# A change to a kernel

A Trainium2 kernel in raw Bass. Each change is traced through the code before it is run; then its result is given, and at the end why.

## The inputs

From the reference program:

~~~python
kernel_name = 'mk_gnn_preln_d4_gnn_r16_37f8c3'
~~~

The reference program's inputs, by name, type and shape:

~~~text
x: float32 [3125, 64]
src: int32 [103125]
dst: int32 [103125]
edge_attr_32: float32 [103125, 32]
edge_attr_64: float32 [103125, 64]
edge_weight: float32 [103125]
edge_weight_n2: float32 [103125]
L0_gnn_W: float32 [64, 64]
L0_gnn_b: float32 [64]
L0_gnn_deg_coeff: float32 [2]
L0_gnn_coeff_param: float32 [3]
L0_gnn_scale_param: float32 [1]
L1_gnn_We: float32 [32, 64]
L1_gnn_be: float32 [64]
L1_gnn_W1: float32 [64, 64]
L1_gnn_b1: float32 [64]
L1_gnn_W2: float32 [64, 64]
L1_gnn_b2: float32 [64]
L1_gnn_eps_gin: float32 []
L1_gnn_gamma: float32 [64]
L1_gnn_beta: float32 [64]
L2_gnn_node_ln_w: float32 [64]
L2_gnn_node_ln_b: float32 [64]
L2_gnn_node_W: float32 [32, 64]
L2_gnn_node_b: float32 [32]
L2_gnn_edge_ln_w: float32 [64]
L2_gnn_edge_ln_b: float32 [64]
L2_gnn_edge_W: float32 [32, 64]
L2_gnn_edge_b: float32 [32]
L2_gnn_red_ln_w: float32 [64]
L2_gnn_red_ln_b: float32 [64]
L2_gnn_red_W: float32 [64, 64]
L2_gnn_red_b: float32 [64]
L3_gnn_W_l: float32 [64, 384]
L3_gnn_W_r: float32 [64, 384]
L3_gnn_att: float32 [6, 64]
L3_gnn_bias: float32 [64]
~~~

## The kernel

This version passes the check below. Parts that the changes do not touch are left out, as marked.

~~~python
import numpy as np
from contextlib import ExitStack, contextmanager
import concourse.bass as bass
from concourse import mybir
F32 = mybir.dt.float32
I32 = mybir.dt.int32
ALU = mybir.AluOpType
ACT = mybir.ActivationFunctionType
AX = mybir.AxisListType.X
DVE = mybir.EngineType.DVE
SP = mybir.EngineType.SP
P = 128
N = 3125
E = 103125
D = 64
# ... lines 16 to 18 left out
TILES = BATCHES * B
PAIRS = BATCHES // 2
NB = -(-(N + P) // P)
NPAD = NB * P
TABLES = B
SROWS = NPAD + P
H = 6
HP = H // 2
# ... lines 27 to 30 left out
class Ctx:
# ... lines 32 to 35 left out
    def sb(self, name, shape, dtype=F32):
        return self.stack.enter_context(self.nc.sbuf_tensor(self.phase + name, shape, dtype))
    def ps(self, name, shape, dtype=F32):
        return self.stack.enter_context(self.nc.psum_tensor(self.phase + name, shape, dtype))
    def sem(self, name):
        self.used.append(self.nc.alloc_semaphore(self.phase + name))
        return self.used[-1]
    def sems(self, *names):
        return [self.sem(n) for n in names]
# ... lines 45 to 54 left out
class Chain:
    def __init__(self, engine, sem):
        self.engine, self.sem, self.count = engine, sem, 0
    def __call__(self, ins):
        self.count += 1
        ins.then_inc(self.sem, 1)
        self.engine.wait_ge(self.sem, self.count)
# ... lines 62 to 71 left out
def wait_past(engine, sem, value):
    if not isinstance(value, int) or value > 0:
        engine.wait_ge(sem, value)
def over(ap, n):
    return ap.unsqueeze(2).to_broadcast([ap.shape[0], ap.shape[1], n])
def rows_over(ap, n):
    return ap.unsqueeze(1).to_broadcast([ap.shape[0], n, ap.shape[1]])
def tiles3(ap, a=B):
# ... lines 80 to 89 stand in the diff
        base_i = c.sb("base_i", [P, TILES], I32)
        za, zb, zc = c.sb("za", [P, TILES]), c.sb("zb", [P, TILES]), c.sb("zc", [P, TILES])
        small = c.sb("small", [P, 16])
# ... lines 93 to 99 stand in the diff
            (k.W0[0:D, :], ins["W0"]), (k.W0[D:D + 1, :], ins["b0"]),
            (k.deg_coeff[:, :], ins["deg_coeff"].partition_broadcast(P)),
            (k.coeff[:, :], ins["coeff_param"].partition_broadcast(P)),
            (k.scale[:, :], ins["scale_param"].partition_broadcast(P)),
            (k.eps_gin[:, :], ins["eps_gin"].partition_broadcast(P)),
            (k.We[:, :], ins["We"]), (k.be[:, :], ins["be"].partition_broadcast(P)),
            (k.W1[:, :], ins["W1"]), (k.b1[:, :], ins["b1"]),
            (k.W2[0:D, :], ins["W2"]), (k.W2[D:D + 1, :], ins["b2"]),
            (k.gamma[:, :], ins["gamma"].partition_broadcast(P)),
            (k.beta[:, :], ins["beta"].partition_broadcast(P)),
            (k.nlw[:, :], ins["nlw"].partition_broadcast(P)),
            (k.nlb[:, :], ins["nlb"].partition_broadcast(P)),
            (k.nW[0:D, :], ins["nWT"]), (k.nW[D:D + 1, :], ins["nb"]),
            (k.elw[:, :], ins["elw"]), (k.elb[:, :], ins["elb"]),
            (k.eW[:, :], ins["eWT"]), (k.eb[:, :], ins["eb"].partition_broadcast(P)),
            (k.rlw[:, :], ins["rlw"]), (k.rlb[:, :], ins["rlb"]),
            (k.rlw_row[:, :], ins["rlw_r"].partition_broadcast(P)),
            (k.rlb_row[:, :], ins["rlb_r"].partition_broadcast(P)),
            (k.rW[0:D, :], ins["rWT"]), (k.rW[D:D + 1, :], ins["rb"]),
            (k.rb[:, :], ins["rb_v"].partition_broadcast(P)),
            (Wlr[0:D, :], ins["Wl"]), (Wlr[D:P, :], ins["Wr"]),
            (att_row[:, :], ins["att_r"].partition_broadcast(P)),
            (k.bias3[:, :], ins["bias"].partition_broadcast(P)),
        ]
        for j in range(HP):
            for o in range(2):
                loads.append((k.Wl_h[o * D:(o + 1) * D, j, :],
                              ins["Wl"][:, (2 * j + o) * D:(2 * j + o + 1) * D]))
# ... lines 128 to 140 stand in the diff
                step = Chain(pool, pool_s)
                exact = dict(allow_small_or_imprecise_dtypes=True)
                pool.iota(k.row0[:, :], pattern=[[1, P]], base=0, channel_multiplier=0, **exact)
                pool.iota(k.row1[:, :], pattern=[[1, P]], base=1, channel_multiplier=0, **exact)
                pool.iota(k.col0[:, :], pattern=[[0, 1]], base=0, channel_multiplier=1, **exact)
                pool.iota(k.col1[:, :], pattern=[[0, 1]], base=1, channel_multiplier=1, **exact)
                step(pool.iota(k.spare_row[:, :], pattern=[[0, 1]], base=NPAD, channel_multiplier=1,
# ... lines 148 to 153 stand in the diff
                act.wait_ge(act_s, 2)
                act.activation(zc[:, :], zb[:, :], ACT.Exp, scale=-1.0).then_inc(act_s, 1)
                act.activation(small[:, 2:3], small[:, 1:2], ACT.Exp, scale=-1.0).then_inc(act_s, 1)
                act.activation(k.coeff_e[:, :], k.coeff_d[:, :], ACT.Exp).then_inc(act_s, 1)
                act.wait_ge(act_s, 5)
                act.activation(zb[:, :], zc[:, :], ACT.Ln, bias=1.0).then_inc(soft_ready, 1)
                act.activation(small[:, 3:4], small[:, 2:3], ACT.Ln, bias=1.0).then_inc(soft_ready, 1)
# ... lines 161 to 167 stand in the diff
                dve.memset(k.zero_o2[:, :], 0)
                dve.memset(k.hT[D:D + 1, :], 1.0)
                step(dve.memset(k.coeff_s[:, :], 0.0))
                dve.wait_ge(loaded, 16 * len(loads))
                dve.wait_ge(pool_s, 1)
# ... lines 173 to 179 left out
                step(dve.tensor_tensor(k.ident[:, :], k.row0[:, :],
                                       k.col0[:, :].to_broadcast([P, P]), ALU.is_equal))
                step(dve.tensor_scalar(k.center[:, :], k.ident[0:D, 0:D], -1.0 / D, None, ALU.add))
# ... lines 183 to 186 left out
                dve.tensor_scalar(za[:, :], w2[:, :], k.deg_coeff[:, 0:1], k.deg_coeff[:, 1:2],
                                  ALU.mult, ALU.add).then_inc(z_ready, 1)
                step(dve.tensor_tensor(dst_f[:, :], k.src_f[:, :], dst_f[:, :], ALU.not_equal))
                step(dve.tensor_tensor(w1[:, :], w1[:, :], dst_f[:, :], ALU.mult))
                dve.wait_ge(soft_ready, 2)
# ... lines 192 to 214 left out
        with nc.psum_tensor("fold", [P, 512], F32) as fold, nc.Block() as block:
            @block.tensor
            def _(pe):
                pe.matmul(fold[0:D, 0:HALF], k.center[:, :], k.eWw[:, :], start=True, stop=True)
                pe.matmul(fold[0:D, 64:64 + D], k.center[:, :], k.rWw[:, :], start=True, stop=True)
                pe.matmul(fold[:, 128:128 + HALF], k.elb_col[:, :], k.eW[:, :],
                          start=True, stop=True)
                pe.matmul(fold[:, 192:192 + D], k.rlb_col[:, :], k.rW[0:D, :],
                          start=True, stop=True).then_inc(done, 1)
            @block.vector
            def _(dve):
                dve.wait_ge(done, 1)
                dve.tensor_copy(k.eR[:, 0:HALF], fold[0:D, 0:HALF])
                dve.tensor_copy(k.eR[:, HALF:HALF + D], k.center[:, :])
                dve.tensor_copy(k.rR[:, 0:D], fold[0:D, 64:64 + D])
# ... lines 230 to 235 stand in the diff
        self.var_ready, self.std_ready = c.sems("variance_ready", "std_ready")
        self.stat = c.sb("stat", [P, 4, NB])
        self.n_dve = self.n_act = 0
# ... lines 239 to 254 left out
def transposed(pe, k, ps, src, rows=P):
    for b in range(NB):
        last = pe.transpose(ps[0:D, b * P:(b + 1) * P], src[:, b, :], k.ident[:, :])
    return last
def node0(nc, k):
    with Ctx(nc, "node0_") as c:
        step_s, h_ready, hT_ready, hTs_ready, wh_ready, nsq_ready, nrm_ready, row_ready, stored = c.sems(
            "dve_step", "h_ready", "hT_in_psum", "hT_ready", "wh_in_psum", "norm_square_ready",
            "norm_ready", "rows_ready", "table_stored")
        norm = Norm(c, k)
        nsq = c.sb("nsq", [P, NB])
        ps = c.ps("node_ps", [P, 4096])
        with nc.Block() as block:
            @block.scalar
            def _(act):
                norm.act(act)
                act.wait_ge(nsq_ready, 1)
                act.activation(k.wh[:, :, D], nsq[:, :], ACT.Sqrt).then_inc(nrm_ready, 1)
            @block.vector
            def _(dve):
                step = Chain(dve, step_s)
                norm.dve(dve, step, k.h[:, :, :], k.x[:, :, :], k.t1[:, :, :])
                dve.tensor_scalar(k.h[:, :, :], k.h[:, :, :], 0.0, None, ALU.max).then_inc(h_ready, 1)
                dve.wait_ge(hT_ready, 1)
                dve.tensor_copy(k.hT[0:D, :], ps[0:D, 0:NPAD]).then_inc(hTs_ready, 1)
                dve.wait_ge(wh_ready, 1)
                step(dve.tensor_copy(k.wh[:, :, 0:D], tiles3(ps[:, 0:NB * D], NB)))
                step(dve.tensor_tensor(k.t1[:, :, :], k.wh[:, :, 0:D], k.wh[:, :, 0:D], ALU.mult))
                dve.tensor_reduce(nsq[:, :], k.t1[:, :, :], AX, ALU.add).then_inc(nsq_ready, 1)
            @block.tensor
            def _(pe):
                pe.wait_ge(h_ready, 1)
                transposed(pe, k, ps, k.h).then_inc(hT_ready, 1)
                pe.wait_ge(hTs_ready, 1)
                for b in range(NB):
                    last = pe.matmul(ps[:, b * D:(b + 1) * D], k.hT[:, b * P:(b + 1) * P],
                                     k.W0[:, :], start=True, stop=True)
                last.then_inc(wh_ready, 1)
# ... lines 293 to 300 stand in the diff
        got = [c.sem(f"partial_loaded{i}") for i in range(TABLES)]
        norm = Norm(c, k)
        part = [c.sb(f"partial{i}", [P, NB, D]) for i in range(4)]
        with nc.Block() as block:
            @block.sync
            def _(sp):
                for i in range(TABLES):
# ... lines 308 to 317 stand in the diff
                norm.act(act)
            @block.vector
            def _(dve):
                step = Chain(dve, step_s)
                step(dve.tensor_scalar(k.t1[:, :, :], k.wh[:, :, 0:D], k.coeff_s[:, 2:3], None, ALU.mult))
                for i in range(TABLES):
                    dve.wait_ge(got[i], 16)
                    step(dve.tensor_tensor(k.t1[:, :, :], k.t1[:, :, :], part[i % 4][:, :, :], ALU.add))
                step(dve.tensor_tensor(k.x[:, :, :], k.x[:, :, :], k.t1[:, :, :], ALU.add))
                norm.dve(dve, step, k.h[:, :, :], k.x[:, :, :], k.t1[:, :, :])
                step(dve.tensor_scalar(k.h[:, :, :], k.h[:, :, :], 0.0, None, ALU.max))
                dve.tensor_tensor(k.t1[:, :, :], k.h[:, :, :], rows_over(k.be[:, :], NB),
                                  ALU.add).then_inc(hb_ready, 1)
                for acc in k.acc:
                    dve.memset(acc, 0.0)
def node2(nc, k):
    with Ctx(nc, "node2_") as c:
        (step_s, hT_ready, gin_ready, m1_ready, r_ready, m2_ready, h_ready, zT_ready, zTs_ready,
         n_ready, l_ready, lT_ready, lTs_ready, e_ready, hn_ready, stored) = c.sems(
            "dve_step", "hT_in_psum", "gin_ready", "mlp1_in_psum", "mlp1_ready", "mlp2_in_psum",
# ... lines 338 to 340 left out
        ps = c.ps("node_ps", [P, 4096])
        chunks = [(o, min(512, NPAD - o)) for o in range(0, NPAD, 512)]
        with nc.Block() as block:
            @block.tensor
            def _(pe):
# ... lines 346 to 352 stand in the diff
                for b in range(NB):
                    last = pe.matmul(ps[:, b * D:(b + 1) * D], k.hT[:, b * P:(b + 1) * P],
                                     k.W2[:, :], start=True, stop=True)
# ... lines 356 to 359 left out
                for b in range(NB):
# ... lines 361 to 366 left out
                for b in range(NB):
                    last = pe.matmul(ps[:, b * D:(b + 1) * D], k.hT[:, b * P:(b + 1) * P],
                                     k.rW[:, :], start=True, stop=True)
                last.then_inc(e_ready, 1)
            @block.scalar
            def _(act):
                act.wait_ge(m1_ready, 1)
                act.activation(k.hT[0:D, :], ps[0:D, 0:NPAD], ACT.Relu, bias=k.b1[:, :]).then_inc(r_ready, 1)
                for _ in range(4):
                    norm.act(act)
            @block.vector
            def _(dve):
                step = Chain(dve, step_s)
# ... lines 380 to 387 stand in the diff
                step(dve.scalar_tensor_tensor(k.t1[:, :, :], k.t1[:, :, :], 0.2, k.t1[:, :, :],
                                              ALU.mult, ALU.max))
                norm.dve(dve, step, k.t2[:, :, :], k.t1[:, :, :], k.h[:, :, :])
                step(dve.tensor_tensor(k.t2[:, :, :], k.t2[:, :, :], rows_over(k.gamma[:, :], NB), ALU.mult))
                step(dve.tensor_tensor(k.t2[:, :, :], k.t2[:, :, :], rows_over(k.beta[:, :], NB), ALU.add))
                step(dve.tensor_tensor(k.x[:, :, :], k.x[:, :, :], k.t2[:, :, :], ALU.add))
                norm.dve(dve, step, k.h[:, :, :], k.x[:, :, :], k.t1[:, :, :])
                step(dve.tensor_scalar(k.h[:, :, :], k.h[:, :, :], 0.0, None, ALU.max))
                norm.dve(dve, step, k.t2[:, :, :], k.h[:, :, :], k.t1[:, :, :])
                step(dve.tensor_tensor(k.t2[:, :, :], k.t2[:, :, :], rows_over(k.nlw[:, :], NB), ALU.mult))
                dve.tensor_tensor(k.t2[:, :, :], k.t2[:, :, :], rows_over(k.nlb[:, :], NB),
                                  ALU.add).then_inc(h_ready, 1)
                dve.wait_ge(zT_ready, 1)
                dve.tensor_copy(k.hT[0:D, :], ps[0:D, 0:NPAD]).then_inc(zTs_ready, 1)
                dve.wait_ge(n_ready, 1)
                step(dve.memset(k.wh[:, :, HALF:D], 0.0))
                step(dve.tensor_copy(k.wh[:, :, 0:HALF], m2[:, :, 0:HALF]))
                dve.scalar_tensor_tensor(k.wh[:, :, 0:HALF], k.wh[:, :, 0:HALF], 0.01,
                                         k.wh[:, :, 0:HALF], ALU.mult, ALU.max).then_inc(hn_ready, 1)
                dve.wait_ge(hn_ready, 1)
                norm.dve(dve, step, k.t2[:, :, :], k.wh[:, :, 0:D], k.t1[:, :, :])
                step(dve.tensor_tensor(k.t2[:, :, :], k.t2[:, :, :], rows_over(k.rlw_row[:, :], NB), ALU.mult))
                dve.tensor_tensor(k.t2[:, :, :], k.t2[:, :, :], rows_over(k.rlb_row[:, :], NB),
                                  ALU.add).then_inc(l_ready, 1)
                dve.wait_ge(lT_ready, 1)
                dve.tensor_copy(k.hT[0:D, :], ps[0:D, 0:NPAD]).then_inc(lTs_ready, 1)
                for acc in k.acc:
                    dve.memset(acc, 0.0)
                dve.wait_ge(e_ready, 1)
                step(dve.tensor_copy(k.t1[:, :, :], m2))
                step(dve.scalar_tensor_tensor(k.local[:, :, :], k.t1[:, :, :], 0.01, k.t1[:, :, :],
                                              ALU.mult, ALU.max))
# ... lines 420 to 426 stand in the diff
    with Ctx(nc, "node3_") as c:
        step_s, a_ready, h_ready, stored = c.sems("dve_step", "sums_in_psum", "h_ready", "table_stored")
        norm = Norm(c, k)
        deg = c.sb("deg", [P, 2, NB])
        ps = c.ps("node_ps", [P, 8, 512])
        PER = 7
        with nc.Block() as block:
            @block.tensor
            def _(pe):
# ... lines 436 to 442 stand in the diff
            def _(act):
                norm.act(act)
            @block.vector
            def _(dve):
                step = Chain(dve, step_s)
                step(dve.tensor_tensor(k.acc[0], k.acc[0], k.acc[1], ALU.add))
                dve.wait_ge(a_ready, 1)
                for g in range(-(-NB // PER)):
                    b0, b1 = g * PER, min(NB, (g + 1) * PER)
                    v = tiles3(ps[:, g, 0:(b1 - b0) * (D + 1)], b1 - b0)
                    step(dve.tensor_tensor(k.t1[:, b0:b1, :], v[:, :, 0:D], k.local[:, b0:b1, :], ALU.add))
                    step(dve.tensor_scalar(deg[:, 0, b0:b1], v[:, :, D], 1.0, None, ALU.add))
                step(dve.reciprocal(deg[:, 1, :], deg[:, 0, :]))
                step(dve.tensor_tensor(k.t1[:, :, :], k.t1[:, :, :], over(deg[:, 1, :], D), ALU.mult))
                step(dve.tensor_tensor(k.x[:, :, :], k.x[:, :, :], k.t1[:, :, :], ALU.add))
                norm.dve(dve, step, k.h[:, :, :], k.x[:, :, :], k.t1[:, :, :])
                dve.tensor_scalar(k.h[:, :, :], k.h[:, :, :], 0.0, None, ALU.max).then_inc(h_ready, 1)
# ... lines 460 to 492 stand in the diff
                dve.tensor_scalar(k.h[:, :, :], k.t1[:, :, :], 0.0, None, ALU.min).then_inc(m_ready, 1)
                step(dve.tensor_scalar(k.t1[:, :, :], k.t1[:, :, :], 0.0, L, ALU.max, ALU.mult))
                step(dve.tensor_tensor(k.x[:, :, :], k.x[:, :, :], k.t1[:, :, :], ALU.add))
                dve.wait_ge(e_ready, 1)
                step(dve.tensor_scalar(k.t2[:, :, :], k.t2[:, :, :], -1.0, L * A, ALU.add, ALU.mult))
# ... lines 498 to 508 stand in the diff
        self.k, self.table, self.slot, self.free = k, table, slot, free
        self.idx = [c.sb(f"gather_idx{h}", [P, B], I32) for h in (0, 1)]
        self.gate = c.sem("pool_gate")
        self.idx_loaded = [c.sem(f"idx_loaded{h}") for h in (0, 1)]
        self.gathered = [c.sem(f"gathered{h}") for h in (0, 1)]
# ... lines 514 to 535 left out
def window_starts(nc, k, engine, t, h):
    return nc.values_load_multi_w_load_instructions(
        k.dst_i[0:1, bass.ds(t * 2 * B + h * B, B)], [engine], min_val=0, max_val=N,
        skip_runtime_bounds_check_because="dst is a node's number, 0 to N - 1, or N in the padding")[1]
# ... lines 540 to 542 left out
def edge0(nc, k):
    with Ctx(nc, "edge0_") as c:
# ... lines 545 to 558 left out
        rows_ready = [c.sem(f"rows_loaded{h}") for h in (0, 1)]
        win_ready = [c.sem(f"window_loaded{h}") for h in (0, 1)]
        scattered = [c.sem(f"scattered{h}") for h in (0, 1)]
        (oht_ready, same_ready, vw_ready, wc_ready, dup_ready, val_ready, sidx_ready, gate2) = c.sems(
            "onehot_ready", "same_ready", "weighted_ready", "dst_rows_in_psum", "sums_in_psum",
            "sums_ready", "scatter_idx_ready", "pool_gate2")
        (rank_done, last_done, stands_done, moved_done, prod_done, norms_done, dot_done, floor_done,
         recip_done, sim_done, parts_done, signed_done, weight_done) = c.sems(
# ... lines 567 to 569 left out
        ga = Gather(c, k, k.t_wh, lambda h, j: g[h][:, j, :], norms_done)
        with nc.Block() as block:
# ... lines 572 to 632 left out
            def _(act):
                act.sem_inc(val_ready, 2)
                def body(t, last):
                    for h in (0, 1):
                        n = 2 * t + h + 1
                        act.wait_ge(dup_ready, n + 2)
                        wait_past(act, scattered[h], B * 16 * t)
                        act.activation(val[h][:, :, :], dup[h][:, :, :], ACT.Copy).then_inc(val_ready, 1)
                pairs(act, body)
# ... lines 642 to 696 left out
def accumulate(nc, dve, k, ps, rows, t, h, n, added):
    for j, base in enumerate(window_starts(nc, k, DVE, t, h)):
        dve.wait_ge(added[j - 2], n if j != 1 else n + 1)
        acc = k.acc[j % 2][0:rows, bass.ds(base, P)]
        dve.tensor_tensor(acc, acc, ps[0:rows, j, :], ALU.add).then_inc(added[j], 1)
def edge1(nc, k):
    with Ctx(nc, "edge1_") as c:
# ... lines 704 to 709 left out
        ea_ready = [c.sem(f"edge_attr_loaded{h}") for h in (0, 1)]
        oh_ready, m_ready, msg_ready, sums_ready = c.sems(
            "onehot_ready", "msg_in_psum", "msg_ready", "sums_in_psum")
        ga = Gather(c, k, k.t_h, lambda h, j: g[h][:, j, :], m_ready)
        added = [c.sem(f"added{j}") for j in range(B)]
        with nc.Block() as block:
            @block.sync
            def _(sp):
                def body(t, last):
                    for h in (0, 1):
                        ga.load(sp, t, h)
                        sp.wait_ge(m_ready, 2 * t + h + 1)
                        sp.dma_start(ea[h][:, :], k.ea32[bass.ds(2 * t + h, 1)].rearrange("a f e -> (a f) e")
                                     ).then_inc(ea_ready[h], 16)
                pairs(sp, body)
            @block.gpsimd
            def _(pool):
                ga.loop(nc, pool)
            @block.tensor
            def _(pe):
                def messages(n, h, tt):
# ... lines 731 to 737 left out
                    mm.then_inc(m_ready, 1)
                pe.sem_inc(sums_ready, 2)
                pe.sem_inc(m_ready, 2)
# ... lines 741 to 755 left out
            def _(act):
                act.sem_inc(msg_ready, 2)
                def body(t, last):
                    for h in (0, 1):
                        n = 2 * t + h + 1
                        act.wait_ge(m_ready, n + 2)
                        act.wait_ge(sums_ready, n)
                        act.activation(msg[h][:, :, :], m[h][:, :, :], ACT.Relu).then_inc(msg_ready, 1)
                pairs(act, body)
            @block.vector
            def _(dve):
                dve.sem_inc(added[B - 2], 1)
                dve.sem_inc(added[B - 1], 2)
                onehot(dve, k, oh[0][:, :, :], 0, 0).then_inc(oh_ready, 1)
                def body(t, last):
                    for h in (0, 1):
                        n = 2 * t + h + 1
                        if not (last and h):
                            onehot(dve, k, oh[1 - h][:, :, :], t + h, 1 - h).then_inc(oh_ready, 1)
                        dve.wait_ge(sums_ready, n + 2)
                        accumulate(nc, dve, k, sp_[h], D, t, h, n, added)
                pairs(dve, body)
def edge2(nc, k):
    with Ctx(nc, "edge2_") as c:
# ... lines 780 to 793 left out
        ea_ready = [c.sem(f"edge_attr_loaded{h}") for h in (0, 1)]
        (hep_ready, sq1, std1_ready, inv1, he_sc, he_b, cat_ready, catTp_ready, catT_ready, rp_ready,
         sq2, std2_ready, inv2, u_sc, u_b, oh_ready, msg_ready, sums_ready, ones_ready) = c.sems(
# ... lines 797 to 801 left out
        added = [c.sem(f"added{j}") for j in range(B)]
        with nc.Block() as block:
            @block.sync
            def _(sp):
                def body(t, last):
                    for h in (0, 1):
                        ga.load(sp, t, h)
                        wait_past(sp, hep_ready, 2 * t + h - 1)
                        sp.dma_start(ea[h][:, :], k.ea64[bass.ds(2 * t + h, 1)].rearrange("a f e -> (a f) e")
                                     ).then_inc(ea_ready[h], 16)
                pairs(sp, body)
            @block.gpsimd
            def _(pool):
                ga.loop(nc, pool)
# ... lines 816 to 861 left out
            def _(act):
                def root(ps, q, n, sq, ready):
# ... lines 864 to 868 left out
                    act.activation(st[:, 3 * q + 1, :], st[:, 3 * q, :], ACT.Sqrt, bias=k.eps[:, :],
                                   scale=1.0 / D).then_inc(ready, 1)
                act.wait_ge(hep_ready, 1)
                root(hep[:, :, HALF:HALF + D], 0, 1, sq1, std1_ready)
                def body(t, first, last):
                    for h in (0, 1):
                        n = 2 * t + h + 1
                        act.wait_ge(catTp_ready, n + 2)
                        act.activation(catT[:, :], catTp[:, :], ACT.Copy).then_inc(catT_ready, 1)
# ... lines 878 to 931 left out
def edge3a(nc, k):
    with Ctx(nc, "edge3a_") as c:
# ... lines 934 to 944 left out
        rows_ready = [c.sem(f"rows_loaded{h}") for h in (0, 1)]
        win_ready = [c.sem(f"window_loaded{h}") for h in (0, 1)]
        kept = [c.sem(f"rows_kept{h}") for h in (0, 1)]
        stored = [c.sem(f"scores_stored{h}") for h in (0, 1)]
        oht_ready, hcTp_ready, hcT_ready, z_ready, terms_ready, summed, scTp_ready, scT_ready = c.sems(
# ... lines 950 to 952 left out
        with nc.Block() as block:
# ... lines 954 to 981 left out
            def _(pool):
                ga.loop(nc, pool, kept)
            @block.tensor
            def _(pe):
                pe.sem_inc(hcTp_ready, 2)
                pe.sem_inc(z_ready, 8)
# ... lines 988 to 1000 left out
                def project(n, h, q):
# ... lines 1002 to 1006 left out
                    mm.then_inc(z_ready, 1)
# ... lines 1008 to 1028 left out
            def _(act):
                act.sem_inc(hcT_ready, 1)
                act.sem_inc(scT_ready, 1)
                def turned(n, h):
                    act.wait_ge(hcTp_ready, n + 2)
                    act.wait_ge(z_ready, 4 * n)
                    act.activation(hcT[h][:, :], hcTp[:, :], ACT.Copy).then_inc(hcT_ready, 1)
                def store(n, h, at, tt):
                    act.wait_ge(scTp_ready, n + 2)
                    wait_past(act, stored[h], 16 * tt)
                    act.activation(scT[h][:, :], scTp[:, :], ACT.Copy).then_inc(scT_ready, 1)
                    act.wait_ge(scT_ready, n + 1)
                    act.dma_start(k.scores_d[:, bass.ds(at, 1)].rearrange("h a b e -> h (a b) e"),
                                  scT[h][:, :]).then_inc(stored[h], 16)
# ... lines 1043 to 1056 left out
                for h in (0, 1):
                    act.wait_ge(stored[h], 16 * PAIRS)
            @block.vector
            def _(dve):
# ... lines 1061 to 1069 left out
                def weigh(n, q):
                    dve.wait_ge(z_ready, 4 * (n - 1) + q + 9)
# ... lines 1072 to 1075 left out
                def sum_terms(n, h, half):
                    dve.wait_ge(terms_ready, 4 * (n - 1) + 2 * half + 4)
# ... lines 1078 to 1096 left out
def softmax(nc, k):
    Q = P
    sc = k.accT[0:Q, 0:H * TILES].rearrange("p (h e) -> p h e", h=H)
    with Ctx(nc, "softmax_") as c:
# ... lines 1101 to 1105 left out
        src = c.sb("src", [Q, TILES], I32)
# ... lines 1107 to 1112 left out
        loaded, step_s, edge_ready, edgeT_ready, carryT_ready, carry_ready, m_ready, p_ready, a_ready, stored = c.sems(
            "loaded", "dve_step", "edge_ready", "edge_t_ready", "carry_t_ready", "carry_ready",
            "shifted_ready", "exp_ready", "alpha_ready", "alpha_stored")
        ps = c.ps("carry_ps", [P, 512])
        with nc.Block() as block:
            @block.sync
            def _(sp):
                runs = k.scores_d.rearrange("h n b e -> h (n b e)").rearrange("h (q e) -> q h e", q=Q)
                sp.dma_start(sc, runs).then_inc(loaded, 16)
                sp.dma_start(ids[:, 0:TILES], k.dst_seq[0:Q * TILES].rearrange("(q e) -> q e", q=Q)
                             ).then_inc(loaded, 16)
                sp.dma_start(ids[:, TILES:TILES + 2],
                             k.dst_seq[TILES:TILES + Q * TILES].rearrange("(q e) -> q e", q=Q)[:, 0:2]
                             ).then_inc(loaded, 16)
                sp.dma_start(src[:, :], k.src_run[:, :]).then_inc(loaded, 16)
                sp.wait_ge(a_ready, 1)
                sp.dma_start(runs, mx[:, :, :]).then_inc(stored, 16)
                sp.wait_ge(stored, 16)
            @block.tensor
            def _(pe):
                for i, (a, o) in enumerate([(1, 0), (H, 0), (H, 2), (H, 0), (H, 2)]):
                    pe.wait_ge(edge_ready, i + 1)
                    pe.transpose(ps[0:a, 0:Q], edge[:, 0, 0:a], k.ident[0:Q, 0:Q])
                    pe.transpose(ps[0:a, P:P + Q], edge[:, 1, 0:a], k.ident[0:Q, 0:Q]
                                 ).then_inc(edgeT_ready, 1)
                    pe.wait_ge(carryT_ready, i + 1)
                    pe.transpose(ps[0:Q, 256:256 + a], carryT[0:a, o:o + Q], k.ident[0:a, 0:a]
                                 ).then_inc(carry_ready, 1)
            @block.scalar
            def _(act):
                act.wait_ge(m_ready, 1)
                act.activation(sc, mx[:, :, :], ACT.Exp).then_inc(p_ready, 1)
            @block.vector
            def _(dve):
# ... lines 1147 to 1169 left out
                dve.wait_ge(loaded, 64)
# ... lines 1171 to 1182 left out
                dve.tensor_tensor(mx[:, :, :], sc, mx[:, :, :], ALU.subtract).then_inc(m_ready, 1)
# ... lines 1184 to 1190 left out
def edge3b(nc, k):
    POOL_T, ACT_T = range(0, 5), range(5, 8)
    with Ctx(nc, "edge3b_") as c:
# ... lines 1194 to 1200 left out
        raw_ready = [c.sem(f"alpha_loaded{h}") for h in (0, 1)]
        st_ready = [c.sem(f"rows_loaded{h}") for h in (0, 1)]
        alp_ready, al_ready, hp_pool, hp_act, oh_ready, zeroed = c.sems(
            "alpha_in_psum", "alpha_ready", "weighted_by_gpsimd",
            "weighted_by_scalar", "onehot_ready", "second_accumulator_zeroed")
        summed = [c.sem(f"sums_in_psum{j}") for j in range(B)]
        added = [c.sem(f"added{j}") for j in range(B)]
# ... lines 1208 to 1213 left out
        with nc.Block() as block:
            @block.sync
            def _(sp):
                def body(t, last):
                    for h in (0, 1):
                        n = 2 * t + h + 1
                        at = bass.ds(2 * t + h, 1)
                        sp.wait_ge(alp_ready, n)
                        sp.dma_start(raw[h][:, :], k.scores_d[:, at].rearrange("h a b e -> h (a b) e")
                                     ).then_inc(raw_ready[h], 16)
                        for used in (hp_pool, hp_act):
                            sp.wait_ge(used, n)
                        sp.dma_start(st[h][:, :, :], k.kept[at].rearrange("a p (b d) -> (a p) b d", b=B)
                                     ).then_inc(st_ready[h], 16)
                pairs(sp, body)
            @block.gpsimd
            def _(pool):
                nc.gpsimd.memset(k.accT2[:, :], 0.0).then_inc(zeroed, 1)
                pool.sem_inc(hp_pool, 2)
                def body(t, last):
                    for h in (0, 1):
                        n = 2 * t + h + 1
                        pool.wait_ge(st_ready[h], 16 * (t + 1))
                        pool.wait_ge(summed[B - 1], n)
                        pool.wait_ge(al_ready, n)
                        weigh(nc.gpsimd, h, POOL_T).then_inc(hp_pool, 1)
                pairs(pool, body)
# ... lines 1241 to 1283 left out
            def _(dve):
# ... lines 1285 to 1297 left out
                def body(t, last):
                    for h in (0, 1):
# ... lines 1300 to 1302 left out
                        for j, base in enumerate(window_starts(nc, k, DVE, t, h)):
                            dve.wait_ge(summed[j], n + 2 if j == B - 1 else n)
                            dve.wait_ge(added[j - 2], n + starts[j - 2] - (j < 2))
                            acc = acc3[j % 2][:, :, bass.ds(base, P)]
                            dve.tensor_tensor(acc, acc, sums[j % 4][:, :, :], ALU.add).then_inc(added[j], 1)
                pairs(dve, body)
def build(nc, ins, out, stop=99):
    k = Kept()
    dram = lambda name, shape: nc.dram_tensor(name, shape, F32).ap()
    k.t_wh = dram("table_wh", (NPAD, WH))
    k.t_h = dram("table_h", (NPAD, D))
    k.t_hn = dram("table_hn", (NPAD, HALF))
    k.t_h3 = dram("table_h3", (NPAD, D))
    k.kept = dram("kept_rows", (BATCHES, P, B * D))
    k.scores_d = dram("scores_by_head", (H, BATCHES, B, P))
    k.scatter_sums = [dram(f"scatter_sums{i}", (SROWS, D)) for i in range(TABLES)]
    k.src_run = ins["src_run"]
    k.src_t, k.dst_row, k.src_row, k.ea32, k.ea64, k.dst_seq = (
        ins["src_t"], ins["dst_row"], ins["src_row"], ins["ea32"], ins["ea64"], ins["dst_seq"])
    with Ctx(nc) as c:
        k.x = c.sb("x", [P, NB, D])
        k.h = c.sb("h", [P, NB, D])
        k.t1 = c.sb("t1", [P, NB, D])
        k.wh = c.sb("wh", [P, NB, WH])
        k.local = c.sb("local", [P, NB, D])
        k.accT = c.sb("accT", [P, HP * NPAD])
# ... lines 1329 to 1335 left out
        k.ident = c.sb("ident", [P, P])
# ... lines 1337 to 1354 left out
        k.eps1 = c.sb("eps1", [P, 1])
        k.We = c.sb("We", [32, D])
        k.be = c.sb("be", [P, D])
        k.W1 = c.sb("W1", [D, D])
# ... lines 1359 to 1378 left out
        k.Wl_h = c.sb("Wl_h", [P, HP, D])
        k.eWw = c.sb("eWw", [D, HALF])
        k.rWw = c.sb("rWw", [D, D])
        k.eR = c.sb("eR", [D, HALF + D])
        k.rR = c.sb("rR", [D, 2 * D])
        k.ec = c.sb("ec", [P, HALF])
# ... lines 1385 to 1390 stand in the diff
        setup(nc, k, ins)
        node0(nc, k)
        edge0(nc, k)
# ... lines 1394 to 1400 left out
        if stop > 3:
            edge3a(nc, k)
            softmax(nc, k)
            with Ctx(nc, "layer3_") as layer:
                k.accT2 = layer.sb("accT2", [P, HP * NPAD])
                edge3b(nc, k)
                node4(nc, k, out)
def kernel(x, src, dst, edge_attr_32, edge_attr_64, edge_weight, edge_weight_n2, L0_gnn_W, L0_gnn_b,
# ... lines 1409 to 1415 left out
    def padded(a, rows, fill=0):
        a = np.asarray(a)
        out = np.full((rows,) + a.shape[1:], fill, a.dtype)
# ... lines 1419 to 1431 left out
    seq = np.full((BATCHES + 1) * ROWS, -2, np.int32)
    seq[0] = -1
    seq[1:1 + BATCHES * ROWS] = padded(dst, TILES * P, N)
    arrays = {
        "x": padded(x, NPAD),
        "src_t": by_tile(src), "dst_t": by_tile(dst, N),
        "src_row": padded(src, TILES * P).reshape(BATCHES, ROWS),
        "src_run": padded(src, TILES * P).reshape(P, TILES),
        "dst_row": padded(dst, TILES * P, N).reshape(BATCHES, ROWS), "dst_seq": seq,
# ... lines 1441 to 1444 left out
        "We": L1_gnn_We, "be": vec(L1_gnn_be), "W1": L1_gnn_W1, "b1": col(L1_gnn_b1),
# ... lines 1446 to 1458 left out
    ins = {name[3:]: nc.dram_tensor(name, a.shape, mybir.dt.from_np(a.dtype), kind="ExternalInput").ap()
           for name, a in arrays.items()}
    out = nc.dram_tensor("out", (N, D), F32, kind="ExternalOutput").ap()
    build(nc, ins, out)
    return _run(nc, [arrays], core_ids=[0]).results[0]["out"]
~~~

## The check

Each version is built for the chip and then run in the instruction-level simulator with its race detector on. The run must end, and the outputs must be finite and agree with the reference within bounds. A version can fail by a data race, a semaphore race, a deadlock, NaN or inf, wrong values, a read of memory that it has not written, or a refusal by the build. The simulator fills memory that was never written with NaN and refuses most reads of bytes that still belong to an earlier tile.

## Change 1, to the kernel above

~~~diff
--- before.py
+++ after.py
@@ -80,10 +80,10 @@
     return ap.rearrange("p (a b) -> p a b", a=a)
 def setup(nc, k, ins):
     with Ctx(nc, "setup_") as c:
-        loaded, chain_s, pool_s, act_s, cleared, zero_ready, z_ready, soft_ready, done = c.sems(
-            "params_loaded", "dve_step", "pool_step", "act_step", "tables_cleared", "zeros_ready",
+        loaded, chain_s, pool_s, act_s, zero_ready, z_ready, soft_ready, done = c.sems(
+            "params_loaded", "dve_step", "pool_step", "act_step", "zeros_ready",
             "softplus_arg_ready", "softplus_parts_ready", "spare")
-        zeros = c.sb("zeros", [P, SROWS // P * D])
+        zeros = k.accT[:, 0:SROWS // P * D]
         w2 = c.sb("deg_v", [P, TILES])
         w1 = c.sb("adj_v", [P, TILES])
         dst_f = c.sb("dst_f", [P, TILES])
@@ -93,7 +93,7 @@
         Wlr, att_row, tmp = c.sb("Wlr", [P, H * D]), c.sb("att_row", [P, H * D]), c.sb("tmp", [P, H * D])
         Watt = c.sb("Watt", [P, H])
         loads = [
-            (k.x[:, :, :], ins["x"].rearrange("(b p) d -> p b d", p=P)),
+            (k.x[:, :, :], ins["x"].rearrange("(p b) d -> p b d", p=P)),
             (k.src_i[:, :], ins["src_t"]), (k.dst_i[:, :], ins["dst_t"]),
             (w1[:, :], ins["w_t"]), (w2[:, :], ins["w2_t"]),
             (base_i[:, :], ins["dst_t"][0:1, :].to_broadcast([P, TILES])),
@@ -128,13 +128,12 @@
         with nc.Block() as block:
             @block.sync
             def _(sp):
-                for dst, src in loads:
+                for dst, src in loads[0::2]:
                     sp.dma_start(dst, src).then_inc(loaded, 16)
                 sp.wait_ge(zero_ready, 1)
                 for i in range(TABLES):
                     sp.dma_start(k.scatter_sums[i].rearrange("(p r) d -> p (r d)", p=P),
-                                 zeros[:, :]).then_inc(cleared, 16)
-                sp.wait_ge(cleared, 16 * TABLES)
+                                 zeros).then_inc(k.tables_cleared, 16)
                 sp.wait_ge(loaded, 16 * len(loads))
             @block.gpsimd
             def _(pool):
@@ -148,6 +147,8 @@
                                **exact))
             @block.scalar
             def _(act):
+                for dst, src in loads[1::2]:
+                    act.dma_start(dst, src).then_inc(loaded, 16)
                 act.wait_ge(z_ready, 1)
                 act.activation(zb[:, :], za[:, :], ACT.Abs).then_inc(act_s, 1)
                 act.activation(small[:, 1:2], small[:, 0:1], ACT.Abs).then_inc(act_s, 1)
@@ -161,7 +162,7 @@
             @block.vector
             def _(dve):
                 step = Chain(dve, chain_s)
-                dve.memset(zeros[:, :], 0.0).then_inc(zero_ready, 1)
+                dve.memset(zeros, 0.0).then_inc(zero_ready, 1)
                 dve.memset(k.eps[:, :], 1e-5)
                 dve.memset(k.zero_i[:, :], 0)
                 dve.memset(k.zero_o[:, :], 0)
@@ -230,6 +231,8 @@
                 dve.tensor_copy(k.rR[:, D:2 * D], k.center[:, :])
                 dve.tensor_tensor(k.ec[:, :], fold[:, 128:128 + HALF], k.eb[:, :], ALU.add)
                 dve.tensor_tensor(k.rc[:, :], fold[:, 192:192 + D], k.rb[:, :], ALU.add)
+def block_columns(ap, b):
+    return ap.rearrange("p (q b) -> p b q", b=NB)[:, b, :]
 class Norm:
     def __init__(self, c, k):
         self.k = k
@@ -293,8 +296,9 @@
             @block.sync
             def _(sp):
                 sp.wait_ge(nrm_ready, 1)
-                sp.dma_start(k.t_wh.rearrange("(b p) d -> p b d", p=P), k.wh[:, :, :]).then_inc(stored, 16)
+                sp.dma_start(k.t_wh.rearrange("(p b) d -> p b d", p=P), k.wh[:, :, :]).then_inc(stored, 16)
                 sp.wait_ge(stored, 16)
+                sp.wait_ge(k.tables_cleared, 16 * TABLES)
 def node1(nc, k):
     with Ctx(nc, "node1_") as c:
         step_s, hb_ready, stored = c.sems("dve_step", "hb_ready", "table_stored")
@@ -308,10 +312,10 @@
                     if i >= 4:
                         sp.wait_ge(step_s, i - 2)
                     sp.dma_start(part[i % 4][:, :, :],
-                                 k.scatter_sums[i][0:NPAD, :].rearrange("(b p) d -> p b d", p=P)
+                                 k.scatter_sums[i][0:NPAD, :].rearrange("(p b) d -> p b d", p=P)
                                  ).then_inc(got[i], 16)
                 sp.wait_ge(hb_ready, 1)
-                sp.dma_start(k.t_h.rearrange("(b p) d -> p b d", p=P), k.t1[:, :, :]).then_inc(stored, 16)
+                sp.dma_start(k.t_h.rearrange("(p b) d -> p b d", p=P), k.t1[:, :, :]).then_inc(stored, 16)
                 sp.wait_ge(stored, 16)
             @block.scalar
             def _(act):
@@ -346,7 +350,7 @@
                 transposed(pe, k, ps, k.h).then_inc(hT_ready, 1)
                 pe.wait_ge(gin_ready, 1)
                 for o, w in chunks:
-                    last = pe.matmul(ps[0:D, o:o + w], k.W1[:, :], k.accT[0:D, o:o + w],
+                    last = pe.matmul(ps[0:D, o:o + w], k.W1[:, :], k.acc[1][0:D, o:o + w],
                                      start=True, stop=True)
                 last.then_inc(m1_ready, 1)
                 pe.wait_ge(r_ready, 1)
@@ -380,8 +384,10 @@
                 step(dve.tensor_scalar(k.eps1[:, :], k.eps_gin[:, :], 1.0, None, ALU.add))
                 step(dve.tensor_tensor(k.acc[0][0:D, :], k.acc[0][0:D, :], k.acc[1][0:D, :], ALU.add))
                 dve.wait_ge(hT_ready, 1)
-                dve.scalar_tensor_tensor(k.accT[0:D, 0:NPAD], ps[0:D, 0:NPAD], k.eps1[0:D, :],
-                                         k.accT[0:D, 0:NPAD], ALU.mult, ALU.add).then_inc(gin_ready, 1)
+                dve.scalar_tensor_tensor(k.acc[1][0:D, :].rearrange("p (b q) -> p b q", b=NB),
+                                         ps[0:D, 0:NPAD].rearrange("p (b q) -> p b q", b=NB), k.eps1[0:D, :],
+                                         k.acc[0][0:D, :].rearrange("p (q b) -> p b q", b=NB),
+                                         ALU.mult, ALU.add).then_inc(gin_ready, 1)
                 dve.wait_ge(m2_ready, 1)
                 m2 = tiles3(ps[:, 0:NB * D], NB)
                 step(dve.tensor_copy(k.t1[:, :, :], m2))
@@ -420,7 +426,7 @@
             @block.sync
             def _(sp):
                 sp.wait_ge(hn_ready, 1)
-                sp.dma_start(k.t_hn.rearrange("(b p) d -> p b d", p=P),
+                sp.dma_start(k.t_hn.rearrange("(p b) d -> p b d", p=P),
                              k.wh[:, :, 0:HALF]).then_inc(stored, 16)
                 sp.wait_ge(stored, 16)
 def node3(nc, k):
@@ -436,7 +442,7 @@
                 pe.wait_ge(step_s, 1)
                 for b in range(NB):
                     o = b % PER * (D + 1)
-                    last = pe.matmul(ps[:, b // PER, o:o + D + 1], k.accT[0:D + 1, b * P:(b + 1) * P],
+                    last = pe.matmul(ps[:, b // PER, o:o + D + 1], block_columns(k.acc[0], b),
                                      k.ident[0:D + 1, 0:D + 1], start=True, stop=True)
                 last.then_inc(a_ready, 1)
             @block.scalar
@@ -460,33 +466,52 @@
             @block.sync
             def _(sp):
                 sp.wait_ge(h_ready, 1)
-                sp.dma_start(k.t_h3.rearrange("(b p) d -> p b d", p=P), k.h[:, :, :]).then_inc(stored, 16)
+                sp.dma_start(k.t_h3.rearrange("(p b) d -> p b d", p=P), k.h[:, :, :]).then_inc(stored, 16)
                 sp.wait_ge(stored, 16)
 def node4(nc, k, out):
     L = 1.0507009873554805
     A = 1.6732632423543772
     with Ctx(nc, "node4_") as c:
-        step_s, o_ready, m_ready, e_ready, x_ready, stored = c.sems(
-            "dve_step", "heads_in_psum", "negative_part_ready", "exp_ready", "x_ready", "out_stored")
-        ps = c.ps("node_ps", [P, 2048])
+        step_s, one_summed, two_summed, oT_ready, copied, o_ready, m_ready, e_ready, x_ready, stored = c.sems(
+            "dve_step", "summed_by_gpsimd", "summed_by_vector", "heads_t_in_psum", "heads_t_ready", "heads_in_psum", "negative_part_ready", "exp_ready", "x_ready", "out_stored")
+        ps = c.ps("node_ps", [P, 4096])
+        half = NPAD // 1024 * 512
+        oT = k.accT2[0:D, 0:NPAD]
+        def part(acc, j):
+            return acc[:, j * NPAD:(j + 1) * NPAD]
         with nc.Block() as block:
+            @block.gpsimd
+            def _(pool):
+                nc.gpsimd.tensor_tensor(part(k.accT, 1), part(k.accT, 1), part(k.accT2, 1),
+                                        ALU.add).then_inc(one_summed, 1)
             @block.tensor
             def _(pe):
+                for i, (j, ready, count) in enumerate([(0, two_summed, 1), (2, two_summed, 2), (1, one_summed, 1)]):
+                    pe.wait_ge(ready, count)
+                    for o in range(0, NPAD, 512):
+                        w = min(512, NPAD - o)
+                        last = pe.matmul(ps[0:D, o:o + w], k.Wl_h[:, j, :], part(k.accT, j)[:, o:o + w],
+                                         start=(i == 0), stop=(i == HP - 1))
+                last.then_inc(oT_ready, 1)
+                pe.wait_ge(copied, 2)
                 for b in range(NB):
-                    for j in range(HP):
-                        for acc in (k.accT, k.accT2):
-                            last = pe.matmul(ps[:, b * D:(b + 1) * D],
-                                             acc[:, j * NPAD + b * P:j * NPAD + (b + 1) * P],
-                                             k.Wl_h[:, j, :], start=(j == 0 and acc is k.accT),
-                                             stop=(j == HP - 1 and acc is k.accT2))
+                    last = pe.matmul(ps[:, b * D:(b + 1) * D], block_columns(oT, b), k.ident[0:D, 0:D],
+                                     start=True, stop=True)
                 last.then_inc(o_ready, 1)
             @block.scalar
             def _(act):
+                act.wait_ge(oT_ready, 1)
+                act.activation(oT[:, 0:half], ps[0:D, 0:half], ACT.Copy).then_inc(copied, 1)
                 act.wait_ge(m_ready, 1)
                 act.activation(k.t2[:, :, :], k.h[:, :, :], ACT.Exp).then_inc(e_ready, 1)
             @block.vector
             def _(dve):
                 step = Chain(dve, step_s)
+                for j in (0, 2):
+                    dve.tensor_tensor(part(k.accT, j), part(k.accT, j), part(k.accT2, j),
+                                      ALU.add).then_inc(two_summed, 1)
+                dve.wait_ge(oT_ready, 1)
+                dve.tensor_copy(oT[:, half:NPAD], ps[0:D, half:NPAD]).then_inc(copied, 1)
                 dve.wait_ge(o_ready, 1)
                 step(dve.tensor_tensor(k.t1[:, :, :], tiles3(ps[:, 0:NB * D], NB),
                                        rows_over(k.bias3[:, :], NB), ALU.add))
@@ -498,11 +523,12 @@
                 dve.tensor_tensor(k.x[:, :, :], k.x[:, :, :], k.t2[:, :, :], ALU.add).then_inc(x_ready, 1)
             @block.sync
             def _(sp):
-                full = N // P
+                full = N // NB
                 sp.wait_ge(x_ready, 1)
-                sp.dma_start(out[0:full * P, :].rearrange("(b p) d -> p b d", p=P),
-                             k.x[:, 0:full, :]).then_inc(stored, 16)
-                sp.dma_start(out[full * P:N, :], k.x[0:N - full * P, full, :]).then_inc(stored, 16)
+                sp.dma_start(out[0:full * NB, :].rearrange("(p b) d -> p b d", b=NB),
+                             k.x[0:full, :, :]).then_inc(stored, 16)
+                sp.dma_start(out[full * NB:N, :].rearrange("(p b) d -> p b d", p=1),
+                             k.x[full:full + 1, 0:N - full * NB, :]).then_inc(stored, 16)
                 sp.wait_ge(stored, 32)
 class Gather:
     def __init__(self, c, k, table, slot, free):
@@ -1385,6 +1411,7 @@
         k.rc = c.sb("rc", [P, D])
         k.elb_col = c.sb("elb_col", [D, P])
         k.rlb_col = c.sb("rlb_col", [D, P])
+        k.tables_cleared = c.sem("tables_cleared")
         k.hT = k.accT[0:D + 1, NPAD:2 * NPAD]
         k.acc = [k.accT[0:D + 1, 0:NPAD], k.accT[0:D + 1, 2 * NPAD:3 * NPAD]]
         k.t2 = k.accT[:, 2 * NPAD:2 * NPAD + NB * D].rearrange("p (b d) -> p b d", b=NB)
~~~

### Trace

1. Hunks in order.
 - `setup`: drops semaphore `cleared`; `zeros` becomes `k.accT[:, 0:SROWS // P * D]`.
 - `x` load: `(b p)` becomes `(p b)`.
 - Loads: split between `sp` (`[0::2]`) and `act` (`[1::2]`). The clearing DMAs increment `k.tables_cleared`, whose wait moves to the end of node0's `sp`.
 - New `block_columns`.
 - Tables `t_wh`, `t_h`, `t_hn`, `t_h3` and the `scatter_sums` loads: `(p b)`.
 - node2: the GIN sum is written to `k.acc[1]` through rearranged views, and the W1 matmul reads `k.acc[1]`.
 - node3: the stationary operand is `block_columns(k.acc[0], b)`.
 - node4: new sums on gpsimd and vector, transposed product, copies into `oT`, second matmul, output stores; `ps` grows to 4096.
 - `build`: `k.tables_cleared`.

2. Numbers. NB = ceil(3253/128) = 26, NPAD = 3328, SROWS = 3456, SROWS // P * D = 27*64 = 1728. `accT` has 3*3328 = 9984 columns. `acc[0]` is 0:3328, `hT` is 3328:6656, `acc[1]` is 6656:9984, `t2` is 6656:8320. `zeros` covers 0:1728. The target `(p r) d -> p (r d)` has r = 27, so 1728 columns, which matches.

3. Can anything overwrite `zeros` while the clearing DMAs still read it? Setup's only other printed write in `accT` is `dve.memset(k.hT[D:D + 1, :], 1.0)` from column 3328. node0 writes `k.hT[0:D, :]`, also from 3328, plus `h`, `t1`, `wh` and `nsq`. The first later writes to columns 0:1728 come after node0's block, which ends behind `sp.wait_ge(k.tables_cleared, 16 * TABLES)`. All TABLES DMAs carry 16 each, so the wait needs the full total. The same wait stands ahead of edge0's scatters into the tables. The semaphore belongs to the outer `Ctx`, so it is not among the setup context's `used`. The memset precedes the DMAs by `zero_ready`. That closes both the source and destination sides.

4. Split loads: do two queues on one `loaded` let a wait pass early? The DMA page of the Trainium skill warns that DMAs sharing a semaphore can fill each other's intermediate counts. Both printed waits, DVE's and `sp`'s, ask for `16 * len(loads)`, the sum over both lists. No subset reaches it. `act` issues its half before waiting for `z_ready`; its DMAs wait for nothing, so there is no cycle. Destinations are those of the old list.

5. Node layout. Node n now sits at partition n // 26, block n % 26. Tables stored with `(p b)` keep row n = node n, so gathers and windows by node number are unaffected. node0's transposition puts node q*26+b at column b*128+q of `hT`, and the matmul on that block returns it to partition q, block b, hence to `wh[:, b, :]`. node1's `part` tiles use the same mapping. Edge phases that use node-layout SBUF directly would be in lines left out; the printed ones use tables and accumulator columns.

6. node2. `accumulate` adds at columns `bass.ds(base, P)`, thus in node order, while `ps` holds blocked order. Element (b, q): `ps` gives column b*128+q, node q*26+b. `acc[0]` under `p (q b) -> p b q` gives column q*26+b. Output is `acc[1]` column b*128+q. For b=0,q=0: 0, 0, 0. For b=1,q=2: ps 130, acc 53, node 53. For b=25,q=127: 3353-26 = 3327 in `acc[0]` and 25*128+127 = 3327 in `ps`. All three agree.
 The preceding add reads `acc[1]` and is closed by `step`; the output does not overlap `acc[0]`. Only `ps` is a PSUM tensor input, and all operands start at partition 0.

7. `acc[1]` shares bytes with `t2`: can `t2` be written before the W1 matmuls finish reading? The first `t2` write on DVE follows `dve.wait_ge(m2_ready, 1)`. PE gets there after the W1 matmuls, and the skill says matmuls complete in program order. The `hT` Relu also waits `m1_ready`. No early write exists.

8. node3: `block_columns(k.acc[0], b)` picks columns q*26+b, shape [65, 128]. Product with the identity puts node q*26+b on partition q, summed with `k.local[:, b, :]` for the same node. The last column for b=25 is 3327, in bounds. `pe.wait_ge(step_s, 1)` follows the add into `acc[0]`. The stationary pattern is a partition dim plus one stride-26 free dim, aligned to fp32.

9. node4 sums. DVE adds parts 0 and 2, raising `two_summed` to 1 and 2 in its FIFO; gpsimd adds part 1, SBUF only. PE waits two_summed>=1 for part 0, >=2 for part 2, one_summed>=1 for part 1. Regions are disjoint, so no add touches what PE reads. Do the three passes accumulate properly? Chunks are o = 0, 512, ..., 3072 with w = 512 six times and 256 last, so one bank per chunk, banks 0 to 6. Each bank gets start at i=0, plain at i=1, stop at i=2; a start never hits a bank with an open partial.

10. `oT` is `accT2[0:64, 0:3328]`, an input to DVE's part 0 add. Both copies wait `oT_ready`, which PE raises after having seen two_summed>=2. gpsimd reads `accT2` only from 3328. Copies: half = 3328//1024*512 = 1536; `act` reads banks 0 to 2, DVE banks 3 to 6, so no bank is shared. `copied` gets one from each and PE waits for 2, so both must land. Columns 0:3328 are all written.

11. Second product: 26 blocks write `ps[:, b*64...]`, columns 0:1664, banks 0 to 3, after both readers finished. Each is start and stop with disjoint columns; the PSUM page says start clears bits, not data, so earlier blocks survive. `o_ready` then frees DVE. `t2` (part 2 of `accT`) is written by Exp only after `m_ready`, behind PE's reads of part 2. `ps` takes 16 KiB per partition, all of PSUM, as the other node phases do after the edge contexts have closed. The ten names match the ten strings in order.

12. Output: full = 3125//26 = 120, so out rows 0:3120 from `x[0:120]`, and rows 3120:3125 from `x[120:121, 0:5, :]`, shape [1, 5, 64] on both sides. Two DMAs, wait 32.

13. Weighing: no fault follows from the printed lines. The riskiest new access is the clearing DMAs' reading of `accT` across setup's end, closed by node0's `sp.wait_ge(k.tables_cleared, 16 * TABLES)`; next is the layout permutation, which agrees in every printed consumer. The forecast is that the version passes, with the left-out edge code as the remaining doubt.

Verdict before the run: it passes the check (chance of passing: 88 in 100).

### Result

The version passed the check.

## Why change 1 passed

A near version failed with a data race:

~~~text
PsumBankConflict: PSUM bank conflict (core 0): Activation READ(node4_node_ps) and the earlier DVE READ(node4_node_ps) both use PSUM bank 3, partitions 0-31, and nothing orders them: the earlier instruction is DVE instruction #6481 and engine Activation is only synchronized with DVE instructions through #6480.
Prior Instruction I-7036 : DVE TensorCopy wait:S[node4_heads_t_in_psum]>=1 out=[dt.float32@layer3_accT2_set+1664:[[9984, 64], [1, 1664]]] in=[dt.float32@node4_node_ps_set+1664:[[4096, 64], [1, 1664]]]  update:S[node4_heads_t_ready]++1
[cut]
~~~

From that version to this one:

~~~diff
--- before.py
+++ after.py
@@ -476,4 +476,5 @@
             "dve_step", "summed_by_gpsimd", "summed_by_vector", "heads_t_in_psum", "heads_t_ready", "heads_in_psum", "negative_part_ready", "exp_ready", "x_ready", "out_stored")
         ps = c.ps("node_ps", [P, 4096])
+        half = NPAD // 1024 * 512
         oT = k.accT2[0:D, 0:NPAD]
         def part(acc, j):
@@ -501,5 +502,5 @@
             def _(act):
                 act.wait_ge(oT_ready, 1)
-                act.activation(oT[:, 0:NPAD // 2], ps[0:D, 0:NPAD // 2], ACT.Copy).then_inc(copied, 1)
+                act.activation(oT[:, 0:half], ps[0:D, 0:half], ACT.Copy).then_inc(copied, 1)
                 act.wait_ge(m_ready, 1)
                 act.activation(k.t2[:, :, :], k.h[:, :, :], ACT.Exp).then_inc(e_ready, 1)
@@ -511,5 +512,5 @@
                                       ALU.add).then_inc(two_summed, 1)
                 dve.wait_ge(oT_ready, 1)
-                dve.tensor_copy(oT[:, NPAD // 2:NPAD], ps[0:D, NPAD // 2:NPAD]).then_inc(copied, 1)
+                dve.tensor_copy(oT[:, half:NPAD], ps[0:D, half:NPAD]).then_inc(copied, 1)
                 dve.wait_ge(o_ready, 1)
                 step(dve.tensor_tensor(k.t1[:, :, :], tiles3(ps[:, 0:NB * D], NB),
~~~

After `oT_ready`, the Activation engine and DVE both read `node_ps` and no semaphore orders one read against the other. Their safety rests on where the columns are divided. A PSUM bank holds 512 fp32 columns, and NPAD is 3328. `half = NPAD // 1024 * 512` is 3 * 512 = 1536, a bank boundary. The Activation read of 0:1536 covers banks 0 to 2, and DVE's read of 1536:3328 covers banks 3 to 6.

The near version split at `NPAD // 2` = 1664. Activation then read 1536:1664 and DVE read 1664:2048 of the same bank 3. The message names exactly that: two reads, bank 3, partitions 0-31, and DVE's input at offset +1664 with length 1664. The columns are disjoint, yet the conflict stands. The deciding rule is on the skill's PSUM page and is repeated in the message: two engines may not use one bank and quadrant at the same time, reads against reads included.

The writes into `oT` are disjoint as well, and `pe.wait_ge(copied, 2)` makes TensorE wait for both readers before it overwrites banks 0 to 3.

On a chip. No chip run of this version is shown, and a pass in the simulator leaves that open.

The trace in hindsight. The forecast was right. Step 10 decided it: half = 1536, "`act` reads banks 0 to 2, DVE banks 3 to 6, so no bank is shared", which recounts correctly. Step 13 ranked the clearing DMAs as the riskiest access, while the near version broke at the split of step 10; the trace had closed that place all the same.

Step 11 is false in one phrase: PSUM is taken whole "as the other node phases do". node0, node2 and node3 do so, but node1 allocates no PSUM tensor. The conclusion is unaffected.

Steps 3 and 5 rested partly on left-out lines, edge0's among them. The result settles the doubt about the edge code for the simulator only.

To carry over. When one PSUM result is divided between two engines that nothing orders, compute the split column and check that it is a multiple of 512 fp32 columns. Disjoint columns are not enough, even when both engines only read.
